# Moving one gathered destination column of five edge blocks from the GpSimd indirect DMAs to register-addressed row loads issued by the sync engine

A Trainium2 kernel in raw Bass, reviewed for correctness before it was run.

## The reference

~~~python
import numpy as np
import jax
import jax.numpy as jnp
def _softmax(x, axis=-1):
    return jax.nn.softmax(x, axis=axis)
def _gelu(x):
    return jax.nn.gelu(x, approximate=True)
def _silu(x):
    return jax.nn.silu(x)
def _sigmoid(x):
    return jax.nn.sigmoid(x)
def _layernorm(x, axis=-1, eps=1e-05):
    m = jnp.mean(x, axis=axis, keepdims=True)
    v = jnp.var(x, axis=axis, keepdims=True)
    return (x - m) / jnp.sqrt(v + eps)
def _scatter_add(tgt, idx, src, axis=0):
    return tgt.at[idx].add(src)
def _segment_sum(src, seg, n):
    return jax.ops.segment_sum(src, seg, n)
kernel_name = 'mk_gnn_resnorm_d1_gnn_r64_c692fb'
def setup_inputs(seed: int=0):
    np.random.seed(seed)
    _w = jnp.asarray
    def _rec_inputs():
        import jax
        import jax.numpy as jnp
        _gk = jax.random.key(seed)
        x = -0.000202 + 1 * jax.random.normal(jax.random.fold_in(_gk, 1), (50000, 64), jnp.float32)
        src = jax.random.randint(jax.random.fold_in(_gk, 2), (25000,), 0, 50000, jnp.int32)
        dst = jnp.minimum((50000 * jax.random.uniform(jax.random.fold_in(_gk, 3), (25000,)) ** 2.0).astype(jnp.int32), 49999)
        _o = jnp.argsort(dst, stable=True)
        src = src[_o]
        dst = dst[_o]
        edge_attr_64 = -6.74381e-05 + 0.999835 * jax.random.normal(jax.random.fold_in(_gk, 12), (25000, 64), jnp.float32)
        edge_type_10 = jax.random.randint(jax.random.fold_in(_gk, 13), (25000,), 0, 10, jnp.int32)
        return (x, src, dst, edge_attr_64, edge_type_10)
    x, src, dst, edge_attr_64, edge_type_10 = _rec_inputs()
    def _L0_gnn_setup():
        import jax, jax.numpy as jnp
        import numpy as np
        NEG_SLOPE = 0.01
        N_NODES = 100000
        N_EDGES = 1250000
        N_REL = 10
        D = 64
        key = jax.random.key(seed)
        ks = jax.random.split(key, 8)
        return {'nfeat': jax.random.normal(ks[0], (N_NODES, D), dtype=jnp.float32), 'efeat': jax.random.normal(ks[1], (N_EDGES, D), dtype=jnp.float32), 'relation_weight': jax.random.normal(ks[2], (N_REL, D, D), dtype=jnp.float32) * (1.0 / np.sqrt(D)), 'res_fc_w': jax.random.normal(ks[3], (D, D), dtype=jnp.float32) * (1.0 / np.sqrt(D)), 'res_fc2_w': jax.random.normal(ks[4], (D, D), dtype=jnp.float32) * (1.0 / np.sqrt(D)), 'src': jax.random.randint(ks[5], (N_EDGES,), 0, N_NODES, dtype=jnp.int32), 'dst': jnp.sort(jax.random.randint(ks[6], (N_EDGES,), 0, N_NODES, dtype=jnp.int32)), 'etype': jax.random.randint(ks[7], (N_EDGES,), 0, N_REL, dtype=jnp.int32)}
    _L0_gnn_all = _L0_gnn_setup()
    _L0_gnn_in = {k: v for k, v in _L0_gnn_all.items() if k in ('relation_weight', 'res_fc_w', 'res_fc2_w')}
    del _L0_gnn_all
    return {'x': x, 'src': src, 'dst': dst, 'edge_attr_64': edge_attr_64, 'edge_type_10': edge_type_10, 'L0_gnn_relation_weight': _L0_gnn_in['relation_weight'], 'L0_gnn_res_fc_w': _L0_gnn_in['res_fc_w'], 'L0_gnn_res_fc2_w': _L0_gnn_in['res_fc2_w']}
def reference(x, src, dst, edge_attr_64, edge_type_10, L0_gnn_relation_weight, L0_gnn_res_fc_w, L0_gnn_res_fc2_w):
    import jax
    import jax.numpy as jnp
    def _L0_gnn_ref(nfeat, efeat, relation_weight, res_fc_w, res_fc2_w, src, dst, etype):
        import jax, jax.numpy as jnp
        import numpy as np
        NEG_SLOPE = 0.01
        N_NODES = 100000
        N_EDGES = 1250000
        N_REL = 10
        D = 64
        n = nfeat.shape[0]
        proj = jnp.einsum('ni,rio->nro', nfeat, relation_weight)
        t_r = proj[src, etype]
        h_r = proj[dst, etype]
        att = jnp.sum(t_r * jnp.tanh(h_r + efeat), axis=-1)
        seg_max = jax.ops.segment_max(att, dst, num_segments=n)
        ex = jnp.exp(att - seg_max[dst])
        seg_sum = jax.ops.segment_sum(ex, dst, num_segments=n)
        a = ex / seg_sum[dst]
        h_nb = jax.ops.segment_sum(nfeat[src] * a[:, None], dst, num_segments=n)
        out = jax.nn.leaky_relu((nfeat + h_nb) @ res_fc_w.T, NEG_SLOPE) + jax.nn.leaky_relu(nfeat * h_nb @ res_fc2_w.T, NEG_SLOPE)
        return out
    x = _layernorm(x + _L0_gnn_ref(x, edge_attr_64, L0_gnn_relation_weight, L0_gnn_res_fc_w, L0_gnn_res_fc2_w, src, dst, edge_type_10), axis=-1)
    return x
_drawn_inputs = setup_inputs
def setup_inputs(seed=0):
    import zlib
    import numpy as np
    out = dict(_drawn_inputs(seed))
    spreads = {}
    factors = {}
    for name, (base, spread) in spreads.items():
        noise = np.random.default_rng([zlib.crc32(name.encode()), seed]).standard_normal(out[name].shape)
        drawn = base * np.exp(spread * noise) if base else spread * noise
        out[name] = jnp.asarray(drawn.astype(out[name].dtype))
    for name, factor in factors.items():
        out[name] = (out[name] * factor).astype(out[name].dtype)
    return out
~~~

## The kernel before

This version passed the check below.

Parts that the change does not touch are left out, as marked.

~~~python
from contextlib import ExitStack
import concourse.bass as bass
from concourse import mybir
ALU = mybir.AluOpType
ACT = mybir.ActivationFunctionType
AX = mybir.AxisListType
F32 = mybir.dt.float32
I32 = mybir.dt.int32
P = 128
DMA = 16
COLS = 8
QUAD = 4
BIG = 3.0e38
NONE = 1.0e30
FAR = 1 << 20
SLOPE = 0.01
EPS = 1e-5
RX = 13
RT = 2
RM = 4
RE = 3
RS = 4
RI = 4
RZ = 6
RO = 3
RW = 12
def wait(eng, sem, value):
    if value > 0:
        eng.wait_ge(sem, value)
def gnn_resnorm(nc, x, src, dst, eattr, etype, relw, resw, resw2, out):
    N, D = x.shape
    E = src.shape[0]
    R = relw.shape[0]
    T = -(-E // P)
    NS = -(-T // COLS)
    DR = 512 // D
    DB = P * DR
    ND = -(-N // DB)
    PL = (N - (ND - 1) * DB) // DR
    PL0 = PL // DMA * DMA
    LASTC = E - (P - 1) * T
    A0 = (P - 1) // DMA * DMA
    assert D == 64 and T % QUAD == 0 and (N - (ND - 1) * DB) % DR == 0 and 0 < LASTC < T and T - LASTC <= E
    def cols(s):
        return min(COLS, T - s * COLS)
    def groups(s):
        return cols(s) // QUAD
    G_BEFORE = [0]
    for s in range(NS):
        G_BEFORE.append(G_BEFORE[-1] + groups(s))
    Q_BEFORE = [2 * n for n in G_BEFORE]
    C_BEFORE = [QUAD * n for n in G_BEFORE]
    def tiles(s):
        return [d for d in range(3 * s + 3, 3 * s + 6) if 0 <= d < ND]
    LAST = NS + 3
    TR_DENSE, TR_PAIR, tr_uses = {}, {}, 0
    for s in range(-1, LAST + 1):
        for d in tiles(s)[0:1]:
            TR_DENSE[d], tr_uses = tr_uses, tr_uses + 1
        if 0 <= s - 2 < NS:
            for g in range(groups(s - 2)):
                TR_PAIR[s - 2, g], tr_uses = tr_uses, tr_uses + 1
        for d in tiles(s)[1:3]:
            TR_DENSE[d], tr_uses = tr_uses, tr_uses + 1
    E_NEED, e_count = [], [0] * RE
    for s in range(NS):
        e_count[s % RE] += (3 if s * COLS < LASTC else 2) * DMA
        E_NEED.append(e_count[s % RE])
    hist = nc.dram_tensor("hist", [P * T, D], F32).ap()
    typ_d = nc.dram_tensor("typ_d", [T, P], F32).ap()
    with ExitStack() as ctx:
        def sb(name, shape, dt=F32):
            return ctx.enter_context(nc.sbuf_tensor(name, shape, dt))
        def ps(name, shape):
            return ctx.enter_context(nc.psum_tensor(name, shape, F32))
        def sem(name):
            return ctx.enter_context(nc.semaphore(name))
        def sems(name, n):
            return [sem(f"{name}{i}") for i in range(n)]
        ident = sb("ident", [P, P])
        before = sb("before", [P, P])
        ones2 = sb("ones2", [P, 2])
        eps_t = sb("eps_t", [P, 1])
        w_rel = sb("w_rel", [P, R, D])
        res_rows = sb("res_rows", [D, 3 * D])
        bd_cat = sb("bd_cat", [P, 2, P])
        bd_both = sb("bd_both", [P, P])
        ends_i = sb("ends_i", [P, 2, T], I32)
        next_i = sb("next_i", [P, 2], I32)
        type_i = sb("type_i", [P, T], I32)
        type_f = sb("type_f", [P, T])
        type_T = sb("type_T", [P, 2, P])
        dst_f0 = sb("dst_f0", [P, T + 1])
        dst_f = sb("dst_f", [P, T + 1])
        same = sb("same", [P, T])
        start = sb("start", [P, T])
        row_i = sb("row_i", [P, T], I32)
        inf_f = sb("inf_f", [P, T + 1])
        sel = sb("sel", [P, T])
        scr = sb("scr", [P, T])
        m_all = sb("m_all", [P, T + 1])
        s_all = sb("s_all", [P, T + 1])
        pbase = sb("pbase", [P, 1])
        fix = sb("fix", [P, 16])
        fix_i = sb("fix_i", [P, 2], I32)
        xsd = sb("xsd", [P, RX, COLS, 2, D])
        typ = sb("typ", [P, RT, COLS * P])
        xm = sb("xm", [P, RM, COLS * P])
        ea = sb("ea", [P, RE, COLS, D])
        es = sb("es", [P, RS, COLS, D])
        g_t = sb("g_t", [P, 512])
        prod = sb("prod", [P, 512])
        wx = sb("wx", [P, COLS, D])
        delta = sb("delta", [P, 2, 2, COLS])
        wd = sb("wd", [P, 2, 2, COLS])
        rs = sb("rs", [P, 2, COLS])
        x_in = sb("x_in", [P, RI, 512])
        dT = sb("dT", [P, 2, 512])
        rd = sb("rd", [P, 2, 512])
        sqd = sb("sqd", [P, 2, 512])
        zd = sb("zd", [P, RZ, 512])
        zsd = sb("zsd", [P, DR])
        o_t = sb("o_t", [P, RO, 512])
        ssq = sb("ssq", [P, 2, 4, COLS])
        sd = sb("sd", [P, 2, 4, COLS])
        rstd = sb("rstd", [P, 2, 4, COLS])
        h_t = sb("h_t", [P, COLS, D])
        uw = sb("uw", [P, COLS, 2, D])
        uwT = sb("uwT", [P, 2, 512])
        l12 = sb("l12", [P, COLS, 2, D])
        zf = sb("zf", [P, COLS, D])
        zs = sb("zs", [P, COLS])
        zcf = sb("zcf", [P, 2, COLS, D])
        sqf = sb("sqf", [P, COLS, D])
        out_r = sb("out_r", [P, RW, COLS, D])
        msk = sb("msk", [P, P])
        off = sb("off", [P, P])
        xfix = sb("xfix", [P, D])
        es_end = sb("es_end", [P, D])
        out_fix = sb("out_fix", [P, D])
        xT_ps = ps("xT_ps", [P, COLS * P])
        t_ps = ps("t_ps", [P, 512])
        h_ps = ps("h_ps", [P, 512])
        tr_ps = ps("tr_ps", [P, 512])
        y_ps = ps("y_ps", [P, 1024])
        s_ps = ps("s_ps", [P, 512])
        YQ = 256
        consts, ident_done, before_done, pbase_done = sem("consts"), sem("ident_done"), sem("before_done"), sem("pbase_done")
        ends_in, type_in, next_in, w_in = sem("ends_in"), sem("type_in"), sem("next_in"), sem("w_in")
        next_set, resT, typeT_done, typeT_out, typ_saved = (
            sem("next_set"), sem("resT"), sem("typeT_done"), sem("typeT_out"), sem("typ_saved"))
        dst_cast, dst_masked, last_done, setup_w, setup_t, setup_d, setup_m = (
            sem("dst_cast"), sem("dst_masked"), sem("last_done"), sem("setup_w"), sem("setup_t"), sem("setup_d"), sem("setup_m"))
        gathered = sems("gathered", RX)
        typ_in = sems("typ_in", RT)
        e_in = sems("e_in", RE)
        x_loaded = sems("x_loaded", RI)
        hist_stored = sems("hist_stored", RS)
        o_stored = sems("o_stored", RO)
        scattered = sems("scattered", RW)
        xT_done, masked, quad_done, eadd_done = sem("xT_done"), sem("masked"), sem("quad_done"), sem("eadd_done")
        tanh_done, prod_done, att_done, max_done = sem("tanh_done"), sem("prod_done"), sem("att_done"), sem("max_done")
        sub_done, delta_done, exp_done, wx_done = sem("sub_done"), sem("delta_done"), sem("exp_done"), sem("wx_done")
        chain_done, den_done, frec_done = sem("chain_done"), sem("den_done"), sem("frec_done")
        tr_in, tr_out, y_done, relu_done = sem("tr_in"), sem("tr_out"), sem("y_done"), sem("relu_done")
        zadd_done, zsum_done, zmid_done, dsq_done, dred_done = (
            sem("zadd_done"), sem("zsum_done"), sem("zmid_done"), sem("dsq_done"), sem("dred_done"))
        sqrt_done, rec_done, dmul_done = sem("sqrt_done"), sem("rec_done"), sem("dmul_done")
        h_done, uw_done, y12_done, pf_done = sem("h_done"), sem("uw_done"), sem("y12_done"), sem("pf_done")
        l_done, z1_done, z2_done, fsum_done, fsub_done = sem("l_done"), sem("z1_done"), sem("z2_done"), sem("fsum_done"), sem("fsub_done")
        fsq_done, red2_done, fmul_done, xfix_done = sem("fsq_done"), sem("red2_done"), sem("fmul_done"), sem("xfix_done")
        fx_pe, fx_v, fx_act, end_in, fix_out = sem("fx_pe"), sem("fx_v"), sem("fx_act"), sem("end_in"), sem("fix_out")
        def turn(n, ring):
            return n // ring + 1
        def x_parts(d):
            if d < ND - 1:
                return [(0, P)]
            return [(0, PL0), (PL0, PL)] if 0 < PL0 < PL else [(0, PL)]
        def x_need(d):
            return (turn(d, RI) + len(x_parts(d)) - 1) * DMA
        def o_need(k):
            mine = [d for d in range(ND) if d % RO == k]
            return sum(len(x_parts(d)) for d in mine) * DMA
        block = ctx.enter_context(nc.Block())
        @block.sync
        def _(sp):
            def table(dram, tile, done):
                rows = dram[0:(P - 1) * T].rearrange("(p c) -> p c", c=T)
                sp.dma_start(tile[0:A0, 0:T], rows[0:A0, :]).then_inc(done, DMA)
                sp.dma_start(tile[A0:P - 1, 0:T], rows[A0:P - 1, :]).then_inc(done, DMA)
                sp.dma_start(tile[P - 1:P, 0:LASTC], dram[(P - 1) * T:E].rearrange("(a c) -> a c", a=1)).then_inc(done, DMA)
                sp.dma_start(tile[P - 1:P, LASTC:T], dram[0:T - LASTC].rearrange("(a c) -> a c", a=1)).then_inc(done, DMA)
            table(src, ends_i[:, 0, :], ends_in)
            table(dst, ends_i[:, 1, :], ends_in)
            def load_x(d):
                if not 0 <= d < ND:
                    return
                if d >= RI:
                    sp.wait_ge(tr_in, TR_DENSE[d - RI] + 1)
                for a, b in x_parts(d):
                    sp.dma_start(x_in[a:b, d % RI, :], x[d * DB + a * DR:d * DB + b * DR, :].rearrange("(p j) f -> p (j f)", j=DR)
                                 ).then_inc(x_loaded[d % RI], DMA)
            def store_o(d):
                sp.wait_ge(dmul_done, d + 1)
                for a, b in x_parts(d):
                    sp.dma_start(out[d * DB + a * DR:d * DB + b * DR, :].rearrange("(p j) f -> p (j f)", j=DR), o_t[a:b, d % RO, :]
                                 ).then_inc(o_stored[d % RO], DMA)
            load_x(0)
            for n, w in enumerate([resw, resw, resw2]):
                sp.dma_start(res_rows[:, n * D:(n + 1) * D], w[:, :]).then_inc(w_in, DMA)
            table(etype, type_i[:, :], type_in)
            for h in range(2):
                sp.dma_start(w_rel[h * D:(h + 1) * D, :, :], relw.rearrange("r i o -> i r o")).then_inc(w_in, DMA)
            heads = dst[T:(P - 1) * T].rearrange("(p c) -> p c", c=T)
            sp.wait_ge(next_set, 1)
            sp.dma_start(next_i[0:P - 2, :], heads[:, 0:2]).then_inc(next_in, DMA)
            sp.dma_start(next_i[P - 2:P - 1, :], dst[(P - 1) * T:(P - 1) * T + 2].rearrange("(a c) -> a c", a=1)).then_inc(next_in, DMA)
            def load_typ(s):
                if not 0 <= s < NS:
                    return
                wait(sp, masked, (s - RT + 1) * R)
                n = cols(s) * P
                sp.dma_start(typ[:, s % RT, 0:n],
                             typ_d.rearrange("c e -> (c e)")[s * COLS * P:s * COLS * P + n].partition_broadcast(P)
                             ).then_inc(typ_in[s % RT], DMA)
            edge_rows = eattr[0:(P - 1) * T, :].rearrange("(p c) f -> p c f", c=T)
            edge_last = eattr[(P - 1) * T:E, :].rearrange("(a c) f -> a c f", a=1)
            def load_e(s):
                if not 0 <= s < NS:
                    return
                wait(sp, eadd_done, s - RE + 1)
                c0, n = s * COLS, cols(s)
                n2 = min(n, LASTC - c0)
                done = e_in[s % RE]
                sp.dma_start(ea[0:A0, s % RE, 0:n, :], edge_rows[0:A0, c0:c0 + n, :]).then_inc(done, DMA)
                sp.dma_start(ea[A0:P - 1, s % RE, 0:n, :], edge_rows[A0:P - 1, c0:c0 + n, :]).then_inc(done, DMA)
                if n2 > 0:
                    sp.dma_start(ea[P - 1:P, s % RE, 0:n2, :], edge_last[:, c0:c0 + n2, :]).then_inc(done, DMA)
            def store_hist(e):
                sp.wait_ge(chain_done, C_BEFORE[e + 1])
                sp.dma_start(hist.rearrange("(p c) f -> p c f", c=T)[:, e * COLS:e * COLS + cols(e), :],
                             es[:, e % RS, 0:cols(e), :]).then_inc(hist_stored[e % RS], DMA)
            load_x(1)
            load_x(2)
            load_e(0)
            sp.wait_ge(typeT_out, 2)
            sp.dma_start(typ_d[0:P, :], type_T[:, 0, :]).then_inc(typ_saved, DMA)
            sp.dma_start(typ_d[P:T, :], type_T[0:T - P, 1, :]).then_inc(typ_saved, DMA)
            sp.wait_ge(typ_saved, 2 * DMA)
            load_typ(0)
            load_x(3)
            load_e(1)
            for s in range(-1, LAST + 1):
                d = 3 * s + 3
                load_typ(s + 1 if s >= 0 else NS)
                load_e(s + 2 if s >= 0 else NS)
                load_x(d + 4)
                load_x(d + 5)
                for n in tiles(s - 1)[0:2]:
                    store_o(n)
                load_x(d + 6)
                for n in tiles(s - 1)[2:3]:
                    store_o(n)
                if 0 <= s - 1 < NS:
                    store_hist(s - 1)
        @block.gpsimd
        def _(pool):
            pool.wait_ge(consts, 2)
            pool.affine_select(ident[:, :], ident[:, :], [[-1, P]], ALU.not_equal, 1.0, base=0,
                               channel_multiplier=1).then_inc(ident_done, 1)
            pool.affine_select(before[:, :], before[:, :], [[-1, P]], ALU.is_ge, 0.0, base=-1,
                               channel_multiplier=1).then_inc(before_done, 1)
            def gather(s):
                wait(pool, z2_done, s - RX + 1)
                for j in range(cols(s)):
                    c = s * COLS + j
                    for side in range(2):
                        pool.indirect_dma_start(
                            xsd[:, s % RX, j, side, :], None, x[:, :],
                            bass.IndirectOffsetOnAxis(ap=ends_i[:, side, c:c + 1], axis=0),
                        ).then_inc(gathered[s % RX], DMA)
            pool.wait_ge(ends_in, 8 * DMA)
            gather(0)
            pool.iota(pbase[:, :], [[0, 1]], base=-1, channel_multiplier=T,
                      allow_small_or_imprecise_dtypes=True).then_inc(pbase_done, 1)
            pool.wait_ge(dst_cast, 2)
            pool.affine_select(dst_f[:, :], dst_f0[:, :], [[-1, T + 1]], ALU.is_ge, float(FAR),
                               base=E - 1, channel_multiplier=-T).then_inc(dst_masked, 1)
            for s in range(1, NS):
                gather(s)
            for k in range(RO):
                pool.wait_ge(o_stored[k], o_need(k))
            top = pool.to_reg(N - 1)
            def scatter(s):
                pool.wait_ge(fmul_done, s + 1)
                for j in range(cols(s)):
                    c = s * COLS + j
                    pool.indirect_dma_start(
                        out[:, :], bass.IndirectOffsetOnAxis(ap=row_i[:, c:c + 1], axis=0),
                        out_r[:, s % RW, j, :], None, bounds_check=top, oob_is_err=False,
                    ).then_inc(scattered[s % RW], DMA)
            pool.wait_ge(setup_d, 9)
            for s in range(NS - 6):
                scatter(s)
            for k in range(RS):
                pool.wait_ge(hist_stored[k], len(range(k, NS, RS)) * DMA)
            pool.indirect_dma_start(
                es_end[:, :], None, hist[:, :],
                bass.IndirectOffsetOnAxis(ap=fix_i[:, 0:1], axis=0)).then_inc(end_in, DMA)
            for s in range(NS - 6, NS):
                scatter(s)
            pool.wait_ge(fx_act, 6)
            pool.indirect_dma_start(
                out[:, :], bass.IndirectOffsetOnAxis(ap=fix_i[:, 1:2], axis=0),
                out_fix[:, :], None, bounds_check=top, oob_is_err=False).then_inc(fix_out, DMA)
            for k in range(RW):
                pool.wait_ge(scattered[k], sum(cols(s) for s in range(k, NS, RW)) * DMA)
            pool.wait_ge(fix_out, DMA)
        @block.tensor
        def _(pe):
            pe.wait_ge(ident_done, 1)
            pe.wait_ge(w_in, 5 * DMA)
            pe.transpose(s_ps[:, 0:D], res_rows[:, 0:2 * D], ident[0:D, 0:D])
            pe.transpose(s_ps[:, D:2 * D], res_rows[:, D:3 * D], ident[0:D, 0:D]).then_inc(resT, 1)
            pe.wait_ge(setup_t, 1)
            pe.transpose(y_ps[:, 0:P], type_f[:, 0:P], ident[:, :])
            pe.transpose(y_ps[0:T - P, P:2 * P], type_f[:, P:T], ident[:, :]).then_inc(typeT_done, 1)
            pe.wait_ge(dst_cast, 2)
            pe.matmul(y_ps[:, 512:512 + P], dst_f0[:, T - 1:T].to_broadcast([P, P]), ident[:, :],
                      start=True, stop=True).then_inc(last_done, 1)
            pe.wait_ge(setup_w, 7)
            def turn_in(s):
                pe.wait_ge(gathered[s % RX], sum(2 * cols(n) for n in range(s % RX, s + 1, RX)) * DMA)
                wait(pe, masked, s * R)
                for j in range(cols(s)):
                    mm = pe.transpose(xT_ps[:, j * P:(j + 1) * P], xsd[:, s % RX, j, :, :].rearrange("p a f -> p (a f)"),
                                      ident[:, :])
                mm.then_inc(xT_done, 1)
            def scores(e):
                pe.wait_ge(prod_done, e + 1)
                wait(pe, delta_done, e)
                if e >= 2:
                    pe.wait_ge(pf_done, Q_BEFORE[e - 1])
                half = cols(e) // 2
                b = (e % 2) * COLS
                for i in range(half):
                    mm = pe.matmul(s_ps[:, b:b + 2 * half].rearrange("p (h i) -> p i h", h=2)[:, i, :],
                                   prod[:, i * P:(i + 1) * P], ones2[:, :], start=True, stop=True)
                mm.then_inc(att_done, 1)
            def add_edges(s):
                pe.wait_ge(e_in[s % RE], E_NEED[s])
                wait(pe, tanh_done, s)
                half = cols(s) // 2
                for i in range(half):
                    for h in range(2):
                        mm = pe.matmul(h_ps[h * D:(h + 1) * D, i * P:(i + 1) * P], ea[:, s % RE, h * half + i, :], ident[:, :],
                                       start=(i == 0), stop=False, skip_group_check=True)
                mm.then_inc(eadd_done, 1)
            def quad(s, r):
                pe.wait_ge(masked, s * R + r + 1)
                if r == 0:
                    wait(pe, prod_done, s)
                b = (s * R + r) % RM
                n = cols(s) // 2 * P
                for h in range(2):
                    pe.matmul(t_ps[h * D:(h + 1) * D, 0:n], w_rel[0:D, r, :], xm[0:D, b, h * n:(h + 1) * n],
                              start=(r == 0), stop=(r == R - 1), skip_group_check=True)
                    mm = pe.matmul(h_ps[(1 - h) * D:(2 - h) * D, 0:n], w_rel[D:P, r, :], xm[D:P, b, (1 - h) * n:(2 - h) * n],
                                   start=False, stop=(r == R - 1), skip_group_check=True)
                mm.then_inc(quad_done, 1)
            def dense_turn(d):
                pe.wait_ge(x_loaded[d % RI], x_need(d))
                wait(pe, tr_out, TR_DENSE[d])
                for j in range(4):
                    mm = pe.transpose(tr_ps[:, j * P:(j + 1) * P], x_in[:, d % RI, j * P:(j + 1) * P], ident[:, :])
                mm.then_inc(tr_in, 1)
            def dense_y(d):
                pe.wait_ge(tr_out, TR_DENSE[d] + 1)
                wait(pe, zadd_done, d)
                for j in range(4):
                    mm = pe.matmul(y_ps[:, j * 2 * P:(j + 1) * 2 * P], dT[:, d % 2, j * P:(j + 1) * P],
                                   bd_cat.rearrange("p k f -> p (k f)"), start=True, stop=True)
                mm.then_inc(y_done, 1)
            def pair_turn(f, g):
                pe.wait_ge(uw_done, f + 1)
                wait(pe, tr_out, TR_PAIR[f, g])
                for j in range(QUAD):
                    mm = pe.transpose(tr_ps[:, j * P:(j + 1) * P], uw[:, g * QUAD + j, :, :].rearrange("p k f -> p (k f)"),
                                      ident[:, :])
                mm.then_inc(tr_in, 1)
            def pair_y(f, q):
                pe.wait_ge(tr_out, TR_PAIR[f, q // 2] + 1)
                wait(pe, pf_done, Q_BEFORE[f] + q)
                wait(pe, delta_done, min(f + 2, NS))
                for j in range(2):
                    k = (q % 2) * 2 + j
                    mm = pe.matmul(s_ps[:, YQ + j * P:YQ + (j + 1) * P], uwT[:, q // 2, k * P:(k + 1) * P], bd_both[:, :],
                                   start=True, stop=True)
                mm.then_inc(y12_done, 1)
            pe.wait_ge(typeT_out, 2)
            pe.wait_ge(setup_m, 3)
            for s in range(-1, LAST + 1):
                main, e, f = 0 <= s < NS, s - 1, s - 2
                D0, D1, D2 = (n if n in tiles(s) else None for n in (3 * s + 3, 3 * s + 4, 3 * s + 5))
                quarters = 2 * groups(f) if 0 <= f < NS else 0
                if D0 is not None:
                    dense_turn(D0)
                if main:
                    add_edges(s)
                if 0 <= e < NS:
                    scores(e)
                if D0 is not None:
                    dense_y(D0)
                if main:
                    quad(s, 0)
                if main:
                    quad(s, 1)
                if main:
                    quad(s, 2)
                if main:
                    quad(s, 3)
                if quarters > 0:
                    pair_turn(f, 0)
                if main:
                    quad(s, 4)
                if quarters > 2:
                    pair_turn(f, 1)
                if main:
                    quad(s, 5)
                if quarters > 0:
                    pair_y(f, 0)
                if D1 is not None:
                    dense_turn(D1)
                if main:
                    quad(s, 6)
                if quarters > 1:
                    pair_y(f, 1)
                if D1 is not None:
                    dense_y(D1)
                if main:
                    quad(s, 7)
                if quarters > 2:
                    pair_y(f, 2)
                if D2 is not None:
                    dense_turn(D2)
                if main:
                    quad(s, 8)
                if s == NS:
                    pe.wait_ge(max_done, NS)
                    pe.wait_ge(masked, NS * R)
                    pe.matmul(xT_ps[:, 0:P], m_all[:, T:T + 1].to_broadcast([P, P]), ident[:, :],
                              start=True, stop=True).then_inc(fx_pe, 1)
                if quarters > 3:
                    pair_y(f, 3)
                if s == NS + 1:
                    pe.wait_ge(fx_v, 8)
                    pe.transpose(xT_ps[:, 512:512 + P], msk[:, :], ident[:, :]).then_inc(fx_pe, 1)
                    pe.wait_ge(fx_v, 9)
                    pe.wait_ge(chain_done, T)
                    pe.wait_ge(den_done, NS)
                    pe.matmul(xT_ps[:, 0:D], off[:, :], es[:, (NS - 1) % RS, cols(NS - 1) - 1, :], start=True, stop=True)
                    pe.matmul(xT_ps[:, D:D + 1], off[:, :], s_all[:, T:T + 1], start=True, stop=True).then_inc(fx_pe, 1)
                if D2 is not None:
                    dense_y(D2)
                if s == NS + 2:
                    pe.wait_ge(fx_v, 15)
                    pe.transpose(xT_ps[:, 512:512 + P], before[:, :], ident[:, :]).then_inc(fx_pe, 1)
                    pe.wait_ge(fx_act, 3)
                    pe.matmul(xT_ps[:, 0:P], msk[:, :], bd_both[:, :], start=True, stop=True).then_inc(fx_pe, 1)
                if main:
                    quad(s, 9)
# ... lines 472 to 474 left out
        def _(act):
# ... lines 476 to 506 left out
            def weigh(e, g):
                act.wait_ge(exp_done, e + 1)
                wait(act, chain_done, C_BEFORE[e])
                for j in range(g * QUAD, (g + 1) * QUAD):
                    ins = act.activation(wx[:, j, :], xsd[:, e % RX, j, 0, :], ACT.Copy, scale=wd[:, e % 2, 0, j:j + 1])
                ins.then_inc(wx_done, 1)
            def heads(f, g):
# ... lines 514 to 538 left out
            def final_out(f, s):
                act.wait_ge(rec_done, s + 1)
                if f >= RW:
                    act.wait_ge(scattered[f % RW], sum(cols(n) for n in range(f % RW, f, RW)) * DMA)
                for j in range(cols(f)):
                    ins = act.activation(out_r[:, f % RW, j, :], zcf[:, f % 2, j, :], ACT.Copy, scale=rstd[:, s % 2, 3, j:j + 1])
                ins.then_inc(fmul_done, 1)
            act.wait_ge(setup_m, 2)
            for s in range(-1, LAST + 1):
                e, f, l, o = s - 1, s - 2, s - 3, s - 4
                D0, D1, D2 = (n if n in tiles(s) else None for n in (3 * s + 3, 3 * s + 4, 3 * s + 5))
                DP = 3 * s + 2 if 3 * s + 2 in tiles(s - 1) else None
                quarters, done = 2 * groups(f) if 0 <= f < NS else 0, tiles(s - 1)
                if 0 <= e < NS:
                    tanh(e)
                if s == 0:
                    act.wait_ge(xT_done, 1)
                    act.copy(xfix[:, :], xsd[:, 0, 0, 1, :]).then_inc(xfix_done, 1)
                if D0 is not None:
                    dense_copy(D0)
                if 0 <= f < NS:
                    for g in range(groups(f)):
                        heads(f, g)
                if D0 is not None:
                    dense_relu(D0)
                if 0 <= e < NS:
                    weights(e)
                    weigh(e, 0)
                if DP is not None:
                    dense_square(DP)
                if quarters > 0:
                    pair_copy(f, 0)
                if 0 <= e < NS and groups(e) > 1:
                    weigh(e, 1)
                if quarters > 2:
# ... lines 574 to 576 left out
                if quarters > 0:
                    pair_out(f, 0)
                if D1 is not None:
                    dense_copy(D1)
                for n in done[0:1]:
                    dense_norm(n)
                if quarters > 1:
                    pair_out(f, 1)
                if D0 is not None:
                    dense_square(D0)
                if 0 <= l < NS:
                    final_square(l)
                if D1 is not None:
                    dense_relu(D1)
                if quarters > 2:
                    pair_out(f, 2)
                if D2 is not None:
                    dense_copy(D2)
                for n in done[1:2]:
                    dense_norm(n)
                if quarters > 3:
                    pair_out(f, 3)
                if D1 is not None:
                    dense_square(D1)
                for n in done[2:3]:
# ... lines 602 to 606 left out
                if s == NS + 2:
# ... lines 608 to 610 left out
                    act.copy(off[:, :], xT_ps[:, 0:P]).then_inc(fx_act, 1)
                if D2 is not None:
                    dense_relu(D2)
                if s == NS + 3:
# ... lines 615 to 621 left out
        def _(v):
# ... lines 623 to 652 left out
            v.wait_ge(next_in, 2 * DMA)
            v.tensor_copy(dst_f0[:, 0:T], ends_i[:, 1, :]).then_inc(dst_cast, 1)
            v.tensor_copy(dst_f0[:, T:T + 1], next_i[:, 0:1]).then_inc(dst_cast, 1)
            def masks_of_ends():
# ... lines 657 to 718 left out
            def sum_one(e, j):
                if j >= cols(e):
                    return
                c = e * COLS + j
                v.wait_ge(wx_done, G_BEFORE[e] + j // QUAD + 1)
                wait(v, chain_done, c)
                if j == 0 and e >= RS:
                    v.wait_ge(h_done, G_BEFORE[e - RS + 1])
                    v.wait_ge(hist_stored[e % RS], e // RS * DMA)
                old = es[:, e % RS, j - 1, :] if j else es[:, (e - 1) % RS, COLS - 1, :]
                v.scalar_tensor_tensor(es[:, e % RS, j, :], old, wd[:, e % 2, 1, j:j + 1], wx[:, j, :],
                                       ALU.mult, ALU.add).then_inc(chain_done, 1)
# ... lines 731 to 764 left out
            def pair(f):
                n = cols(f)
                xd = xsd[:, f % RX, 0:n, 1, :]
                v.wait_ge(h_done, G_BEFORE[f + 1])
                if f > 0:
# ... lines 770 to 781 left out
            def final_add_x(f):
                n = cols(f)
                v.wait_ge(z1_done, f + 1)
                v.tensor_tensor(zf[:, 0:n, :], zf[:, 0:n, :], xsd[:, f % RX, 0:n, 1, :], ALU.add).then_inc(z2_done, 1)
            def final_sum(f):
                n = cols(f)
                v.wait_ge(z2_done, f + 1)
                v.tensor_reduce(zs[:, 0:n], zf[:, 0:n, :], AX.X, ALU.add).then_inc(fsum_done, 1)
            def final_centre(f):
# ... lines 791 to 801 left out
            for s in range(-1, LAST + 1):
                main, e, f, l = 0 <= s < NS, s - 1, s - 2, s - 3
                D0, D1, D2 = (n if n in tiles(s) else None for n in (3 * s + 3, 3 * s + 4, 3 * s + 5))
                DP = 3 * s + 2 if 3 * s + 2 in tiles(s - 1) else None
                on, ending, late = 0 <= e < NS, 0 <= f < NS, 0 <= l < NS
                if DP is not None:
                    dense_total(DP)
                if on:
# ... lines 810 to 816 left out
                if on:
                    score_max(e)
                if DP is not None:
                    dense_centre(DP)
                if main:
# ... lines 822 to 832 left out
                if main:
                    mask(s, 5)
                if DP is not None:
                    dense_sum(DP)
                if D0 is not None:
                    dense_add(D0)
                if on:
# ... lines 840 to 843 left out
                if on:
                    sum_one(e, 2)
                    sum_one(e, 3)
                if D0 is not None:
                    dense_total(D0)
                if late:
# ... lines 850 to 857 left out
                if main:
                    mask(s, 8)
                if D0 is not None:
                    dense_centre(D0)
                if on:
# ... lines 863 to 866 left out
                if main:
                    mask(s, 9)
                if D1 is not None:
                    dense_add(D1)
                if D1 is not None:
                    dense_total(D1)
                if D1 is not None:
                    dense_centre(D1)
                if late:
# ... lines 876 to 882 left out
                if ending:
                    leaky(f)
                    final_add(f)
                    final_add_x(f)
                if D0 is not None:
                    dense_sum(D0)
                if s == NS:
# ... lines 890 to 902 left out
                    v.tensor_scalar(fix[:, 5:6], fix[:, 4:5], -1.0, None, ALU.mult).then_inc(fx_v, 1)
                if D1 is not None:
                    dense_sum(D1)
                if s == NS + 1:
# ... lines 907 to 941 left out
                if s == NS + 3:
                    v.wait_ge(fx_act, 5)
                    v.reciprocal(fix[:, 12:13], fix[:, 11:12]).then_inc(fx_v, 1)
                if D2 is not None:
                    dense_add(D2)
def kernel(**inputs):
# ... lines 948 to 952 left out
    for name in ["x", "src", "dst", "edge_attr_64", "edge_type_10", "L0_gnn_relation_weight", "L0_gnn_res_fc_w",
# ... lines 954 to 956 left out
        args.append(nc.dram_tensor(f"in_{name}", a.shape, mybir.dt.from_np(a.dtype), kind="ExternalInput").ap())
    args.append(nc.dram_tensor("out", inputs["x"].shape, F32, kind="ExternalOutput").ap())
    gnn_resnorm(nc, *args)
    return run_bass_kernel_spmd(nc, [arrays], core_ids=[0]).results[0]["out"]
~~~

## The change

The GpSimd queue issues every indirect gather of node rows, and this change takes some of that work off it. For blocks 6, 10, 14, 18 and 22, the last destination column is no longer gathered by GpSimd. The sync engine loads the node ids into registers eight at a time and issues one 64-float row DMA per partition, four chunks per pipeline step, so a block's 128 rows are all issued before the tensor engine turns that block. The tensor engine waits on the reduced `gathered` count plus a new `rows_in` count.

~~~diff
--- before.py
+++ after.py
@@ -61,8 +61,13 @@
             for g in range(groups(s - 2)):
                 TR_PAIR[s - 2, g], tr_uses = tr_uses, tr_uses + 1
         for d in tiles(s)[1:3]:
             TR_DENSE[d], tr_uses = tr_uses, tr_uses + 1
+    ROW_BLOCKS = list(range(6, 26, 4))
+    CHUNK = 8
+    PER_STEP = 4
+    def columns(s):
+        return [(j, side) for j in range(cols(s)) for side in range(2) if not (s in ROW_BLOCKS and (j, side) == (cols(s) - 1, 1))]
     E_NEED, e_count = [], [0] * RE
     for s in range(NS):
         e_count[s % RE] += (3 if s * COLS < LASTC else 2) * DMA
         E_NEED.append(e_count[s % RE])
@@ -102,8 +107,9 @@
         s_all = sb("s_all", [P, T + 1])
         pbase = sb("pbase", [P, 1])
         fix = sb("fix", [P, 16])
         fix_i = sb("fix_i", [P, 2], I32)
+        row_ids = sb("row_ids", [1, len(ROW_BLOCKS), P], I32)
         xsd = sb("xsd", [P, RX, COLS, 2, D])
         typ = sb("typ", [P, RT, COLS * P])
         xm = sb("xm", [P, RM, COLS * P])
         ea = sb("ea", [P, RE, COLS, D])
@@ -151,8 +157,9 @@
             sem("next_set"), sem("resT"), sem("typeT_done"), sem("typeT_out"), sem("typ_saved"))
         dst_cast, dst_masked, last_done, setup_w, setup_t, setup_d, setup_m = (
             sem("dst_cast"), sem("dst_masked"), sem("last_done"), sem("setup_w"), sem("setup_t"), sem("setup_d"), sem("setup_m"))
         gathered = sems("gathered", RX)
+        rows_in, ids_in = sem("rows_in"), sem("ids_in")
         typ_in = sems("typ_in", RT)
         e_in = sems("e_in", RE)
         x_loaded = sems("x_loaded", RI)
         hist_stored = sems("hist_stored", RS)
@@ -239,8 +246,28 @@
             def store_hist(e):
                 sp.wait_ge(chain_done, C_BEFORE[e + 1])
                 sp.dma_start(hist.rearrange("(p c) f -> p c f", c=T)[:, e * COLS:e * COLS + cols(e), :],
                              es[:, e % RS, 0:cols(e), :]).then_inc(hist_stored[e % RS], DMA)
+            ids = [sp.alloc_register(f"id{i}") for i in range(CHUNK)]
+            def load_ids(k):
+                c = ROW_BLOCKS[k] * COLS + cols(ROW_BLOCKS[k]) - 1
+                every = dst[0:(P - 1) * T].rearrange("(p c) -> c p", c=T)
+                sp.dma_start(row_ids[0:1, k, 0:P - 1], every[c:c + 1, :], allow_slow_non_contiguous=True).then_inc(ids_in, DMA)
+                last = (P - 1) * T + c if c < LASTC else c - LASTC
+                sp.dma_start(row_ids[0:1, k, P - 1:P], dst[last:last + 1].rearrange("(a c) -> a c", a=1)).then_inc(ids_in, DMA)
+            def rows_at(n):
+                k, part = divmod(n, P // CHUNK)
+                if not 0 <= n < len(ROW_BLOCKS) * (P // CHUNK):
+                    return
+                s, j = ROW_BLOCKS[k], cols(ROW_BLOCKS[k]) - 1
+                if part == 0:
+                    sp.wait_ge(ids_in, 2 * len(ROW_BLOCKS) * DMA)
+                    wait(sp, z2_done, s - RX + 1)
+                p0 = part * CHUNK
+                sp.load(ids, row_ids[0:1, k, p0:p0 + CHUNK])
+                for i in range(CHUNK):
+                    node = sp.snap(ids[i], min_val=0, max_val=N - 1)
+                    sp.dma_start(xsd[p0 + i:p0 + i + 1, s % RX, j, 1, :], x[bass.DynSlice(node, 1), :]).then_inc(rows_in, DMA)
             load_x(1)
             load_x(2)
             load_e(0)
             sp.wait_ge(typeT_out, 2)
@@ -249,19 +276,25 @@
             sp.wait_ge(typ_saved, 2 * DMA)
             load_typ(0)
             load_x(3)
             load_e(1)
+            for k in range(len(ROW_BLOCKS)):
+                load_ids(k)
             for s in range(-1, LAST + 1):
                 d = 3 * s + 3
                 load_typ(s + 1 if s >= 0 else NS)
                 load_e(s + 2 if s >= 0 else NS)
+                rows_at((s - 1) * PER_STEP)
                 load_x(d + 4)
                 load_x(d + 5)
+                rows_at((s - 1) * PER_STEP + 1)
                 for n in tiles(s - 1)[0:2]:
                     store_o(n)
+                rows_at((s - 1) * PER_STEP + 2)
                 load_x(d + 6)
                 for n in tiles(s - 1)[2:3]:
                     store_o(n)
+                rows_at((s - 1) * PER_STEP + 3)
                 if 0 <= s - 1 < NS:
                     store_hist(s - 1)
         @block.gpsimd
         def _(pool):
@@ -271,15 +304,14 @@
             pool.affine_select(before[:, :], before[:, :], [[-1, P]], ALU.is_ge, 0.0, base=-1,
                                channel_multiplier=1).then_inc(before_done, 1)
             def gather(s):
                 wait(pool, z2_done, s - RX + 1)
-                for j in range(cols(s)):
+                for j, side in columns(s):
                     c = s * COLS + j
-                    for side in range(2):
-                        pool.indirect_dma_start(
-                            xsd[:, s % RX, j, side, :], None, x[:, :],
-                            bass.IndirectOffsetOnAxis(ap=ends_i[:, side, c:c + 1], axis=0),
-                        ).then_inc(gathered[s % RX], DMA)
+                    pool.indirect_dma_start(
+                        xsd[:, s % RX, j, side, :], None, x[:, :],
+                        bass.IndirectOffsetOnAxis(ap=ends_i[:, side, c:c + 1], axis=0),
+                    ).then_inc(gathered[s % RX], DMA)
             pool.wait_ge(ends_in, 8 * DMA)
             gather(0)
             pool.iota(pbase[:, :], [[0, 1]], base=-1, channel_multiplier=T,
                       allow_small_or_imprecise_dtypes=True).then_inc(pbase_done, 1)
@@ -329,9 +361,11 @@
             pe.matmul(y_ps[:, 512:512 + P], dst_f0[:, T - 1:T].to_broadcast([P, P]), ident[:, :],
                       start=True, stop=True).then_inc(last_done, 1)
             pe.wait_ge(setup_w, 7)
             def turn_in(s):
-                pe.wait_ge(gathered[s % RX], sum(2 * cols(n) for n in range(s % RX, s + 1, RX)) * DMA)
+                pe.wait_ge(gathered[s % RX], sum(len(columns(n)) for n in range(s % RX, s + 1, RX)) * DMA)
+                if s in ROW_BLOCKS:
+                    pe.wait_ge(rows_in, (ROW_BLOCKS.index(s) + 1) * P * DMA)
                 wait(pe, masked, s * R)
                 for j in range(cols(s)):
                     mm = pe.transpose(xT_ps[:, j * P:(j + 1) * P], xsd[:, s % RX, j, :, :].rearrange("p a f -> p (a f)"),
                                       ident[:, :])
~~~

## The check

The check is the build for the chip, then a run in the instruction-level simulator with its race detector on. The run must end, and the outputs must be finite and agree with the reference within bounds. The ways it can end:

A. it passes
B. a data race: two accesses to the same memory (SBUF, PSUM or DRAM) that nothing orders, a PSUM bank conflict among them
C. a semaphore race: a wait that different increments can meet, or an increment or clear that is not ordered with a wait and can change what the wait sees
D. deadlock or hang: instructions wait on each other for ever, whether the build finds the cycle, the simulator stops, or the run times out
E. NaN or inf turns up in an output or on the way
F. wrong values: finite, but they differ from the reference by more than the check allows
G. a read of memory that was never written or still holds another tile's data, or an access out of bounds
H. the build refuses the kernel: no space, an operand or instruction that the hardware rules do not allow, or a check of the builder such as low-precision accumulation
I. the chip stops the program with an error

## The review, before the run

Sizes: T = 196, NS = 25, LASTC = 108, `ROW_BLOCKS` = [6, 10, 14, 18, 22]. There are 16 chunks per block and 80 in all. `rows_at((s - 1) * PER_STEP + i)` issues block k's rows in SP steps 1+4k to 4+4k.

**Least trusted: `rows_in`.** All five blocks share one DMA semaphore, and `turn_in` waits for `(ROW_BLOCKS.index(s) + 1) * P * DMA`. For block 6 that is 2048, which should mean its own 128 rows.

- Block 10's first chunk, n = 16, is issued in SP step 5. Before it, SP has only waited for `masked` ≥ 50 (`load_typ(6)`) and `eadd_done` ≥ 5 (`load_e(7)`).
- `turn_in` itself is called in left-out lines. `turn_in(s)` waits for `masked` ≥ s*R, and the loop starts at -1, so `turn_in(6)` should stand at the end of PE step 5, after `quad(5, 9)`, which needs `masked` ≥ 60.
- Nothing SP waits for before chunk 16 depends on that `rows_in` wait. Block 10's increments can therefore arrive while PE is still waiting for 2048.
- Each row adds 16, so a late row of block 6 can be replaced in the count by an early row of block 10.

The Trainium skill's DMA page says that completion is not FIFO per issuing engine. It warns that two DMAs in flight on one semaphore can satisfy a wait meant for the first. The same overlap recurs at blocks 10, 14 and 18.

Every other repeating DMA semaphore shown is a ring that is refilled only after its consumer has passed. `gathered[s % RX]` follows `z2_done`, `e_in` follows `eadd_done`, `x_loaded` follows `tr_in`, and `typ_in` follows `masked`. `rows_in` has neither a ring nor such a guard. Two alternating semaphores, or holding the next block until the previous `xT_done`, would close it. A checker could also report the unordered xsd write against the PE transpose.

**Checked and found safe**
- `ids_in`: ten DMAs, and the wait is for all 10*16. The id slices are disjoint.
- Ids: c = 55, 87, 119, 151, 183. Partition 127 uses `c - LASTC` from 119 on, which matches `table`.
- `gathered`: `len(columns(n))` is 15 for row blocks and is used by both issuer and waiter.
- Slot reuse: `wait(sp, z2_done, s - RX + 1)` is the pool's own condition. It asks for 2, 6 and 10 for blocks 14, 18 and 22, all met several steps earlier.
- Deadlock: block 6's last chunk follows `store_o(14)` in SP step 4. That needs step-4 ACT work, not `turn_in(6)`.
- Shapes: both row DMA sides are [1, 64]; node is bounded to 0..N-1; x is never written.
- Registers: SP reloads `ids` in program order, and each value passes through `snap` before use.

**Space.** The SBUF tensors sum to about 205,268 bytes per partition before the change. `row_ids` adds 2,560, for 207,828 against about 212,992 usable. It fits, with roughly 5 KB left before alignment padding.

**Builder.** There are 640 `snap` calls, an eight-register `sp.load`, and a strided id load with its permission flag. Running out of registers is possible, but no shown line proves it.

**Numerics** are unchanged, since the same rows reach the same places.

Chances: A 0.20, B 0.08, C 0.60, D 0.02, E 0.01, F 0.01, G 0.01, H 0.06, I 0.01.

Forecast: C.

## The result

The version failed with a semaphore race.

~~~text
SemaphoreRace: PE (I-7315) waits for semaphore $133 rows_in >= 2048, which can be met by SP (I-133) (incremented it to 16), SP (I-140) (incremented it to 32), SP (I-147) (incremented it to 48), SP (I-154) (incremented it to 64), SP (I-161) (incremented it to 80), SP (I-168) (incremented it to 96), SP (I-175) (incremented it to 112), SP (I-182) (incremented it to 128), SP (I-194) (incremented it to 144), SP (I-201) (incremented it to 160), SP (I-208) (incremented it to 176), SP (I-215) (incremented it to 192), SP (I-222) (incremented it to 208), SP (I-229) (incremented it to 224), SP (I-236) (incremented it to 240), SP (I-243) (incremented it to 256), SP (I-255) (incremented it to 272), SP (I-262) (incremented it to 288), SP (I-269) (incremented it to 304), SP (I-276) (incremented it to 320), SP (I-283) (incremented it to 336), SP (I-290) (incremented it to 352), SP (I-297) (incremented it to 368), SP (I-304) (incremented it to 384), SP (I-316) (incremented it to 400), SP (I-323) (incremented it to 416), SP (I-330) (incremented it to 432), SP (I-337) (incremented it to 448), SP (I-344) (incremented it to 464), SP (I-351) (incremented it to 480), SP (I-358) (incremented it to 496), SP (I-365) (incremented it to 512), SP (I-381) (incremented it to 528), SP (I-388) (incremented it to [cut]
~~~

## The repair

A later version passed the same check. Against the failing version:

~~~diff
--- before.py
+++ after.py
@@ -152,19 +152,19 @@
         s_ps = ps("s_ps", [P, 512])
         YQ = 256
         consts, ident_done, before_done, pbase_done = sem("consts"), sem("ident_done"), sem("before_done"), sem("pbase_done")
         ends_in, type_in, next_in, w_in = sem("ends_in"), sem("type_in"), sem("next_in"), sem("w_in")
         next_set, resT, typeT_done, typeT_out, typ_saved = (
             sem("next_set"), sem("resT"), sem("typeT_done"), sem("typeT_out"), sem("typ_saved"))
         dst_cast, dst_masked, last_done, setup_w, setup_t, setup_d, setup_m = (
             sem("dst_cast"), sem("dst_masked"), sem("last_done"), sem("setup_w"), sem("setup_t"), sem("setup_d"), sem("setup_m"))
         gathered = sems("gathered", RX)
-        rows_in, ids_in = sem("rows_in"), sem("ids_in")
+        rows_in, ids_in = sems("rows_in", len(ROW_BLOCKS)), sem("ids_in")
         typ_in = sems("typ_in", RT)
         e_in = sems("e_in", RE)
         x_loaded = sems("x_loaded", RI)
         hist_stored = sems("hist_stored", RS)
         o_stored = sems("o_stored", RO)
         scattered = sems("scattered", RW)
         xT_done, masked, quad_done, eadd_done = sem("xT_done"), sem("masked"), sem("quad_done"), sem("eadd_done")
         tanh_done, prod_done, att_done, max_done = sem("tanh_done"), sem("prod_done"), sem("att_done"), sem("max_done")
         sub_done, delta_done, exp_done, wx_done = sem("sub_done"), sem("delta_done"), sem("exp_done"), sem("wx_done")
@@ -260,19 +260,19 @@
                     return
                 s, j = ROW_BLOCKS[k], cols(ROW_BLOCKS[k]) - 1
                 if part == 0:
                     sp.wait_ge(ids_in, 2 * len(ROW_BLOCKS) * DMA)
                     wait(sp, z2_done, s - RX + 1)
                 p0 = part * CHUNK
                 sp.load(ids, row_ids[0:1, k, p0:p0 + CHUNK])
                 for i in range(CHUNK):
                     node = sp.snap(ids[i], min_val=0, max_val=N - 1)
-                    sp.dma_start(xsd[p0 + i:p0 + i + 1, s % RX, j, 1, :], x[bass.DynSlice(node, 1), :]).then_inc(rows_in, DMA)
+                    sp.dma_start(xsd[p0 + i:p0 + i + 1, s % RX, j, 1, :], x[bass.DynSlice(node, 1), :]).then_inc(rows_in[k], DMA)
             load_x(1)
             load_x(2)
             load_e(0)
             sp.wait_ge(typeT_out, 2)
             sp.dma_start(typ_d[0:P, :], type_T[:, 0, :]).then_inc(typ_saved, DMA)
             sp.dma_start(typ_d[P:T, :], type_T[0:T - P, 1, :]).then_inc(typ_saved, DMA)
             sp.wait_ge(typ_saved, 2 * DMA)
             load_typ(0)
             load_x(3)
@@ -358,19 +358,19 @@
             pe.transpose(y_ps[:, 0:P], type_f[:, 0:P], ident[:, :])
             pe.transpose(y_ps[0:T - P, P:2 * P], type_f[:, P:T], ident[:, :]).then_inc(typeT_done, 1)
             pe.wait_ge(dst_cast, 2)
             pe.matmul(y_ps[:, 512:512 + P], dst_f0[:, T - 1:T].to_broadcast([P, P]), ident[:, :],
                       start=True, stop=True).then_inc(last_done, 1)
             pe.wait_ge(setup_w, 7)
             def turn_in(s):
                 pe.wait_ge(gathered[s % RX], sum(len(columns(n)) for n in range(s % RX, s + 1, RX)) * DMA)
                 if s in ROW_BLOCKS:
-                    pe.wait_ge(rows_in, (ROW_BLOCKS.index(s) + 1) * P * DMA)
+                    pe.wait_ge(rows_in[ROW_BLOCKS.index(s)], P * DMA)
                 wait(pe, masked, s * R)
                 for j in range(cols(s)):
                     mm = pe.transpose(xT_ps[:, j * P:(j + 1) * P], xsd[:, s % RX, j, :, :].rearrange("p a f -> p (a f)"),
                                       ident[:, :])
                 mm.then_inc(xT_done, 1)
             def scores(e):
                 pe.wait_ge(prod_done, e + 1)
                 wait(pe, delta_done, e)
                 if e >= 2:
~~~

## Why

**The fault.** All 640 row DMAs increment one semaphore:

`sp.dma_start(xsd[p0 + i:p0 + i + 1, ...], x[bass.DynSlice(node, 1), :]).then_inc(rows_in, DMA)`

The tensor engine gives that one counter a running target:

`pe.wait_ge(rows_in, (ROW_BLOCKS.index(s) + 1) * P * DMA)`

For block 6 the target is 1 * 128 * 16 = 2048, the value in the message. The wait is meant to say that block 6's 128 rows have landed. It says only that 2048 has been counted, from whichever of the 640 DMAs have been issued by then.

**Why other increments can reach it.** `rows_at((s - 1) * PER_STEP + i)` issues chunks 0 to 15, block 6, in SP steps 1 to 4. Chunk 16, the first of block 10, is issued in step 5.

- For block 10 the line `wait(sp, z2_done, s - RX + 1)` asks for 10 - 13 + 1 = -2, so `wait` emits nothing.
- In step 5 before chunk 16, `load_typ(6)` waits for `masked` >= 50 and `load_e(7)` for `eadd_done` >= 5.
- In step 4, beside the same two waits at lower counts, the waits are on `tr_in` for dense tiles 15 to 17, on `dmul_done` up to 15, and in `store_hist(3)` on `chain_done` >= 32. All of these concern work up to step 4.

None of these needs `turn_in(6)` to have passed. The call of `turn_in` is in left-out lines. Its own next wait, `masked` >= 6 * 10 = 60, fits a place at the end of PE step 5.

So SP can issue block 10 rows while PE still waits for block 6. A row of block 10 that finishes early adds 16 in place of a late row of block 6. Different sets of increments can meet 2048, and that is what the tool reports.

**What the message shows.** The visible part lists SP increments from 16 up to 528 and then stops. The first 32 stand in four groups of eight, as four chunks of `CHUNK = 8` would give. The entries belonging to block 10 are not in the printed part. That they are the ones at fault follows from the code and from the repair.

By the same reasoning the waits of 4096, 6144 and 8192 for blocks 10, 14 and 18 were open too. The wait of 10240 for block 22 was not, because it is the sum of all 640 increments. The printed part of the message names only the wait of 2048, so the others are not confirmed by a run.

**The repair.** Three lines change, and all three are needed.

- `sems("rows_in", len(ROW_BLOCKS))` makes five semaphores.
- `.then_inc(rows_in[k], DMA)` sends each row to the semaphore of its own block.
- `pe.wait_ge(rows_in[ROW_BLOCKS.index(s)], P * DMA)` waits for 2048 on that block's semaphore.

`k` comes from `divmod(n, P // CHUNK)` and is the index into `ROW_BLOCKS`, so issuer and waiter agree. Each semaphore receives exactly 128 * 16 = 2048 in the whole program. Only that full set can meet the wait. This is a cure and not a silencing, since a passed wait now proves that the block's rows have landed.

The register loads, `ids_in`, `columns(s)`, the changed `gathered` count and the `z2_done` guard are unchanged in the later version, which passed. None of them is at fault.

**Not settled.** The evidence does not show how often the wait would pass early in practice. It also does not show whether the checker would have reported a data race on `xsd` had the semaphore check not come first. Two alternating semaphores would probably do as well, since block 14's first chunk follows `load_typ(10)`, which waits for `masked` >= 90 (not run).

## On a chip

It could do harm: the Trainium skill's page "DMA: Bandwidth & Descriptors" says that when two DMAs in flight share a semaphore, early completions of the later one can fill the count for the earlier, and it reports stale data seen on trn2 from this. Here PE could transpose an `xsd` row before its DMA has landed, and the output could then be wrong. Whether the timing of this kernel would ever bring that about is not shown.

## The review in hindsight

The review named the cause and the letter. The deciding step was to compare the place where SP issues "Block 10's first chunk, n = 16" with the place where PE waits for 2048, and to find that nothing SP waits for depends on that wait. Setting `rows_in` beside `gathered[s % RX]`, `e_in` and the other rings then showed that it, unlike those, had neither a ring nor a guard. It also rightly left block 22 out of the list of exposed waits.

One sentence is loose. "SP has only waited for `masked` ≥ 50 (`load_typ(6)`) and `eadd_done` ≥ 5 (`load_e(7)`)" covers step 5 alone. The step 4 waits on `tr_in`, `dmul_done` and `chain_done` >= 32 also come before chunk 16. The third bullet covers them by assertion and does not list them. Written out, they all concern work up to step 4, so the conclusion stands.

Both cures it offered differ from the one used. The later version gave each block its own semaphore.

## What to carry to other kernels

When many DMAs add to one semaphore and a wait asks for a running total, check whether any DMA beyond that total can be issued before the wait has passed. If it can, while counted ones are still in flight, the count does not say which transfers landed, even when one engine issues them all in order. Either give each batch its own semaphore with a wait for its full count, or hold the next batch until the consumer has passed. When work moves off a ringed semaphore onto a new one, check that the ring or guard moves with it.
